# A change to a kernel

A Trainium2 kernel in raw Bass. Each change is traced through the code before it is run; then its result is given, and at the end why.

## The inputs

From the reference program:

~~~python
kernel_name = 'mk_adaln_d1_jaxref_r4_47b42b'
~~~

The reference program's inputs, by name, type and shape:

~~~text
L0_attn_input_: float32 [4, 512, 512]
L0_attn_in_proj_w: float32 [3136, 512]
L0_attn_conv1d_weight: float32 [2048, 1, 4]
L0_attn_conv1d_bias: float32 [2048]
L0_attn_z_bias: float32 [1024]
L0_attn_D: float32 [64]
L0_attn_out_proj_w: float32 [512, 1024]
L0_ffn_weight: float32 [512, 512]
L0_ffn_bias: float32 [512]
L0_c: float32 [4, 512]
L0_wmod: float32 [512, 3072]
~~~

## The kernel

This version passes the check below. Parts that the changes do not touch are left out, as marked.

~~~python
from contextlib import ExitStack
import concourse.bass as bass
from concourse import mybir
F32 = mybir.dt.float32
F32R = mybir.dt.float32r
ALU = mybir.AluOpType
ACT = mybir.ActivationFunctionType
P = 128
NB, L, D = 4, 512, 512
DI, NG, NS, NH = 1024, 8, 64, 64
HD = DI // NH
HG = NH // NG
KC = D // P
Q = 64
NC = L // Q
GP = NG // 2
U_TOK = 2 * Q
UPS = L // U_TOK
STEPS = GP * NB
NU = STEPS * UPS
NT = 6
KS = 4
BIG = 16384.0
DT_MAX = 87.0
EPS = 1e-5
R_NEG, R_POS, R_ALL = 64, 80, 84
class Step:
    def __init__(self, gp, b):
        self.gp, self.b = gp, b
    def n(self, per_step, off):
        return self.gp * (4 * per_step) + (per_step * self.b + off)
    def next(self):
        return Step(self.gp, self.b + 1) if self.b < 3 else Step(self.gp + 1, 0)
    def prev(self):
        return Step(self.gp, self.b - 1) if self.b else Step(self.gp - 1, 3)
    @property
    def par(self):
        return self.b % 2
def wait(eng, sem, count):
    if not isinstance(count, int) or count > 0:
        eng.wait_ge(sem, count)
class Shared:
    pass
def overlaid(nc, ctx, name, shape):
    with nc.sbuf_tensor(name, shape, F32R) as early:
        pass
    late = ctx.enter_context(nc.sbuf_tensor(name + "_place", shape, F32))
    return early, late
def adaln_kernel(nc, x, w_in, conv_w, conv_b, z_bias, d_skip, w_out, w_ffn, b_ffn, cond, w_mod, out):
    with ExitStack() as ctx:
        s = Shared()
        def sb(name, shape, dt=F32):
            return ctx.enter_context(nc.sbuf_tensor(name, shape, dt))
        s.bank = [ctx.enter_context(nc.psum_tensor(f"bank{i}", [P, 512], F32)) for i in range(6)]
        s.pair = ctx.enter_context(nc.psum_tensor("pair", [P, 2, 512], F32))
        s.bank += [s.pair[:, 0, :], s.pair[:, 1, :]]
        s.ident = sb("ident", [P, P])
# ... lines 58 to 69 left out
        s.d_y = [ctx.enter_context(nc.semaphore(f"d_y{t}")) for t in range(4)]
        s.d_x = [ctx.enter_context(nc.semaphore(f"d_x{t}")) for t in range(4)]
        s.y_d = nc.dram_tensor("y_scratch", (NG * P, NB * L), F32).ap()
        s.ea_d = nc.dram_tensor("ea_scratch", (NB * NH, L), F32).ap()
        s.dd_d = nc.dram_tensor("dd_scratch", (NB * NH, L), F32).ap()
        s.a_d = nc.dram_tensor("a_scratch", (2, NB * NH, L), F32).ap()
        s.na_d = nc.dram_tensor("na_scratch", (2, NB * NH, L), F32).ap()
        s.cd_d = nc.dram_tensor("cd_scratch", (NH, NB * NC), F32).ap()
        s.g_d = nc.dram_tensor("gate_scratch", (2, NB, D), F32).ap()
        with ExitStack() as main_ctx:
            def sbm(name, shape, dt=F32):
                return main_ctx.enter_context(nc.sbuf_tensor(name, shape, dt))
# ... lines 82 to 89 left out
def tile_rows(gp, t):
    if t < 2:
        return (2 * gp + t) * P
    if t < 4:
        return gp * P + (DI if t == 2 else DI + NG * NS)
    return (2 * gp + t - 4) * P + DI + 2 * NG * NS
def prologue(nc, s, x, w_in, conv_w, conv_b, z_bias, d_skip, cond, w_mod):
    with ExitStack() as ctx:
        def sb(name, shape, dt=F32):
            return ctx.enter_context(nc.sbuf_tensor("p_" + name, shape, dt))
        def sem(name):
            return ctx.enter_context(nc.semaphore("p_" + name))
# ... lines 102 to 111 left out
        rows, rabs, rsg = sb("rows", [NB, 2, D]), sb("rabs", [NB, 2, D]), sb("rsg", [NB, 2, D])
# ... lines 113 to 115 left out
        R_, E_, DEN, SV, TT_, PL, DT, TMP = [sb(f"a{i}", [P, 2, L]) for i in range(8)]
# ... lines 117 to 131 left out
        N_SMALL = 10 + 2
        A_SUM, A_END, A_LO, A_DD = 17, 18, 19, 21
        B_HI, B_EA, B_CD, B_WE, B_NEG = 1, 2, 3, 4, 5
        SEC = [1, 0, 4, 3, 2, 5]
        MOD, DTB, GATE, WB, WE = (s.bank[6], s.bank[2]), s.bank[0:2], s.bank[3:5], s.bank[5:7], (s.bank[7], s.bank[0])
# ... lines 137 to 141 left out
            def load_x(i):
                if i >= 4:
                    sp.wait_ge(ln_n, i - 3)
                sp.dma_start(xt[:, i % 4, :], xv[i]).then_inc(d_x[i % 4], 16)
            def load_section(n):
                if n >= 2:
                    sp.wait_ge(mod_pe, n - 1)
                sp.dma_start(wm[:, n % 2, :, :], wmv[:, :, SEC[n] * D:(SEC[n] + 1) * D]).then_inc(d_wm[n % 2], 16)
            def load_weights(t):
                if t >= 2:
                    sp.wait_ge(wt_pe, 2 * (t - 2) + 2)
                sp.dma_start(wraw[:, t % 2, :], w_in[tile_rows(0, t):tile_rows(0, t) + P, :]).then_inc(d_w[t % 2], 16)
# ... lines 154 to 190 left out
        def _(pool):
# ... lines 192 to 201 left out
            def low_part(n):
                b, k = n // KC, n % KC
                pool.wait_ge(h_act, n + 1)
                pool.tensor_tensor(s.h_lo[:, b, k, :], hf[:, n % 2, :], s.h_hi[:, b, k, :].bitcast(F32),
                                   ALU.subtract).then_inc(h_lo[0], 1)
# ... lines 207 to 253 left out
            def negate(pb):
                pool.wait_ge(a_act[pb], B_CD)
                pool.wait_ge(a_v[pb], A_LO)
                pool.tensor_scalar(PL[:, pb, :], SV[:, pb, :], -1.0, None, ALU.mult).then_inc(a_pool[pb], 1)
            def weights(n):
                t, w = n // 2, slice(2 * (n % 2), 2 * (n % 2) + 2)
                pool.wait_ge(w_act, n + 1)
                pool.tensor_tensor(s.w_lo[:, t, w, :], wst[:, n % 2, :].rearrange("p (k r) -> p k r", k=2),
                                   s.w_hi[:, t, w, :].bitcast(F32), ALU.subtract).then_inc(w_pool, 1)
# ... lines 263 to 269 left out
        def _(dve):
            dve.wait_ge(d_c, 16)
            dve.wait_ge(th_ready, 1)
            dve.scalar_tensor_tensor(out=sc4, in0=th4, scalar=1.0, in1=c4,
                                     op0=ALU.add, op1=ALU.mult).then_inc(sc_ready, 1)
            dve.wait_ge(sct_pe, 1)
            dve.tensor_scalar(scT[:, :, :], s.bank[4][:, 0:KC * NB].rearrange("p (k b) -> p k b", k=KC),
                              0.5, None, ALU.mult).then_inc(sct_ready, 1)
            def modulation(n):
                dve.wait_ge(mod_pe, n // 2 * 2 + 2)
                dve.tensor_scalar(s.mod_t[:, n, :, :],
                                  MOD[n // 2][:, n * KC * NB:(n + 1) * KC * NB].rearrange("p (k b) -> p k b", k=KC),
                                  1.0 - n % 2, None, ALU.add).then_inc(mod_ready, 1)
            def statistics(i):
                dve.wait_ge(d_x[i % 4], 16 * (i // 4 + 1))
                dve.bn_stats(st[:, i % 2, :], xt[:, i % 4, :]).then_inc(ln_bn, 1)
                dve.wait_ge(ln_bn, i + 1)
                if i >= 2:
                    dve.wait_ge(ln_rs, i - 1)
                    dve.wait_ge(ln_n, i - 1)
                dve.bn_aggr(mv[:, i % 2, :], st[:, i % 2, :]).then_inc(ln_st, 1)
            def normalize(i):
                dve.wait_ge(ln_rs, i + 1)
                if i >= 2:
                    dve.wait_ge(t_pe, i - 1)
                dve.tensor_scalar(xn[:, i % 2, :], xt[:, i % 4, :], mv[:, i % 2, 0:1], rstd[:, i % 2, 1:2],
                                  ALU.subtract, ALU.mult).then_inc(ln_n, 1)
            def low_part(n):
                b, k = n // KC, n % KC
                dve.wait_ge(h_act, n + 1)
                dve.tensor_tensor(s.h_lo[:, b, k, :], hf[:, n % 2, :], s.h_hi[:, b, k, :].bitcast(F32),
                                  ALU.subtract).then_inc(h_lo[1], 1)
# ... lines 302 to 315 left out
            dve.wait_ge(d_small, 16 * N_SMALL)
            dve.tensor_scalar(s.gpc[:, :, :], s.gpc[:, :, :], 0.5, None, ALU.mult).then_inc(gpc_half, 1)
            done = [0, 0]
            def link(pb, ins):
                done[pb] += 1
                ins.then_inc(a_v[pb], 1)
            def linked(pb):
                dve.wait_ge(a_v[pb], done[pb])
            def half_of(pb):
                return (t[:, pb, :] for t in (R_, E_, DEN, SV, TT_, PL, DT, TMP))
# ... lines 326 to 392 left out
            dve.wait_ge(gate_v, 2)
            dve.tensor_scalar(rsg[:, :, :], rsg[:, :, :], -1.0, None, ALU.add).then_inc(gate_v, 1)
            dve.tensor_scalar(rabs[:, :, :], rabs[:, :, :], 0.25, None, ALU.max).then_inc(gate_v, 1)
            dve.wait_ge(gate_v, 4)
            for n in range(2):
                dve.tensor_tensor(rows[:, n, :], rsg[:, n, :], rabs[:, n, :], ALU.mult).then_inc(gate_ready, 1)
        @block.scalar
        def _(act):
# ... lines 401 to 418 left out
            act.activation(wa_hi[:, :, 64:128], s.bank[5][:, 0:KC * NH].rearrange("p (k h) -> p k h", k=KC),
                           ACT.Copy).then_inc(wa_act, 1)
            act.wait_ge(mod_ready, 2)
            def make_h(n):
                b, k = n // KC, n % KC
                act.wait_ge(t_pe, 4 * b + 4)
                scale, bias = s.mod_t[:, 0, k, b:b + 1], s.mod_t[:, 1, k, b:b + 1]
                act.activation(s.h_hi[:, b, k, :], s.bank[4 * (b % 2) + k][:, :], ACT.Identity, scale=scale, bias=bias).then_inc(h_hi, 1)
                if n >= 2:
                    act.wait_ge(h_lo[n % 2], n // 2)
                act.activation(hf[:, n % 2, :], s.bank[4 * (b % 2) + k][:, :], ACT.Identity, scale=scale, bias=bias).then_inc(h_act, 1)
            def softplus_inputs(pb):
                act.wait_ge(a_v[pb], 1)
                act.activation(E_[:, pb, :], DTB[pb][:, :], ACT.Abs).then_inc(a_exp[pb], 1)
                act.wait_ge(a_exp[pb], 1)
                act.activation(E_[:, pb, :], E_[:, pb, :], ACT.Exp, scale=-1.0).then_inc(a_exp[pb], 1)
            def decays(pb):
                act.wait_ge(a_v[pb], A_SUM)
                act.activation(E_[:, pb, :].bitcast(F32R), PL[:, pb, :], ACT.Copy).then_inc(a_act[pb], 1)
                act.activation(TT_[:, pb, :], PL[:, pb, :], ACT.Exp).then_inc(a_act[pb], 1)
                act.activation(cde[:, pb, :], PL[:, pb, :].rearrange("p (c q) -> p c q", q=Q)[:, :, Q - 1], ACT.Exp)\
                   .then_inc(a_act[pb], 1)
                act.wait_ge(a_v[pb], A_END)
                act.activation(TMP[:, pb, :], TMP[:, pb, :], ACT.Exp).then_inc(a_act[pb], 1)
                act.wait_ge(a_act[pb], B_HI)
                act.activation(R_[:, pb, :], E_[:, pb, :], ACT.Copy, scale=-1.0).then_inc(a_act[pb], 1)
            def end_decays(pb):
                act.wait_ge(we_pe, pb + 1)
                for i in range(UPS):
                    act.activation(s.wend[:, :, 2 * pb:2 * pb + 2, i, :],
                                   WE[pb][:, i * P:(i + 1) * P].rearrange("p (q g h) -> p g q h", q=2, g=GP),
                                   ACT.Copy).then_inc(we_ev, 1)
            def weights(n):
                t, hh = n // 2, n % 2
                act.wait_ge(wt_pe, n + 1)
                act.activation(s.w_hi[:, t, 2 * hh:2 * hh + 2, :],
                               WB[hh][:, 0:2 * P].rearrange("p (k r) -> p k r", k=2), ACT.Copy)
                if n >= 2:
                    act.wait_ge(w_pool, n - 1)
                act.activation(wst[:, hh, :], WB[hh][:, 0:2 * P], ACT.Copy).then_inc(w_act, 1)
            for n in range(16):
                make_h(n)
# ... lines 461 to 463 left out
            for i in range(2):
                act.activation(s.R[:, i, :, :].rearrange("p q n -> p (q n)"), stage[:, :], ACT.Copy).then_inc(kcopy, 1)
                act.activation(s.Lm[:, i, :, :].rearrange("p q n -> p (q n)"), lstage[:, :], ACT.Copy).then_inc(kcopy, 1)
            for n in range(2 * NT):
                weights(n)
# ... lines 469 to 482 left out
            def section(n):
                pe.wait_ge(d_wm[n % 2], 16 * (n // 2 + 1))
                if n >= 2:
                    pe.wait_ge(mod_ready, 2)
                for m in range(KC):
                    for k in range(KC):
                        ins = pe.matmul(MOD[n // 2][:, (n * KC + m) * NB:(n * KC + m + 1) * NB],
                                        wm[:, n % 2, k, m * P:(m + 1) * P], scT[:, k, :],
                                        start=(k == 0), stop=(k == KC - 1))
                ins.then_inc(mod_pe, 1)
            def turn(i):
                b = i // 4
                pe.wait_ge(ln_n, i + 1)
                if i == 4:
                    pe.wait_ge(mod_ready, 2)
                    pe.wait_ge(wa_dve, 1)
                if b >= 2 and i % 4 == 0:
                    pe.wait_ge(h_act, 4 * (b - 1))
                for k in range(KC):
                    ins = pe.transpose(s.bank[4 * (b % 2) + k][:, (i % 4) * P:(i % 4 + 1) * P], xn[:, i % 2, k * P:(k + 1) * P],
                                       s.ident[:, :])
                ins.then_inc(t_pe, 1)
# ... lines 505 to 517 left out
            def end_decays(pb):
                pe.wait_ge(a_act[pb], B_WE)
                for i in range(UPS):
                    ins = pe.transpose(WE[pb][:, i * P:(i + 1) * P], TMP[:, pb, i * P:(i + 1) * P], s.ident[:, :])
                ins.then_inc(we_pe, 1)
# ... lines 523 to 574 left out
TILES, PART_AT, TILE_END = tile_order()
TILE_NO = {nt: k for k, nt in enumerate(TILES)}
CONVS = [sum(t < 4 for _, t in TILES[:k]) for k in range(len(TILES) + 1)]
CONV_LAG = {0: 1, 1: 2, 2: 1, 3: 2}
TANH_LAG = {0: 3, 1: 4, 2: 3, 3: 4, 4: 2, 5: 2}
SILU_LAG = {0: 4, 1: 4, 2: 4, 3: 5, 4: 2, 5: 3}
def due(slot, lag):
    return [k for k, end in TILE_END.items() if TILES[k][1] in lag and end + lag[TILES[k][1]] == slot + 8]
W_ORDER = [0, 1, 2, 3, 5, 4]
W_AT = {16 + 15: 0, 32: 1, 35: 2, 36: 3, 39: 4, 40: 5, 43: 6, 44: 7, 59: 8, 60: 9, 63: 10, 64: 11}
def piece_at(slot):
    gp, r = slot // 64, slot % 64
    if r == 0 and gp > 0:
        return (gp - 1) * 12 + 11
    if r in W_AT and gp < GP - 1:
        return gp * 12 + W_AT[r]
    return None
def main_part(nc, s, x, w_in, w_out, w_ffn):
    with ExitStack() as ctx:
        def sb(name, shape, dt=F32):
            return ctx.enter_context(nc.sbuf_tensor("m_" + name, shape, dt))
        def sem(name):
            return ctx.enter_context(nc.semaphore("m_" + name))
        wraw = sb("wraw", [P, 2, D])
        wst = sb("wst", [P, 2, 2 * P])
        cd = sb("cd", [P, GP, HG, NB * NC])
        cv = sb("cv", [P, 3, L])
        xs, gate = sb("xs", [P, 2, 2, L]), sb("gate", [P, 2, L])
        Bt = sb("Bt", [P, 2, L])
        Ct = sb("Ct", [P, 2, 2, L])
        ea, dd = sb("ea", [P, 2, 2, L]), sb("dd", [P, 2, L])
        M = sb("M", [P, 2, 2, HG * Q])
        Xp = sb("Xp", [P, 2, 2 * HG, 32])
        Xw = sb("Xw", [P, 2, HG * HD])
        BTs = sb("BTs", [P, P])
        S, S1 = sb("S", [P, 4, HG * HD]), sb("S1", [P, 2, HG * HD])
        y1 = sb("y1", [P, 2, 2, L])
        t1 = sb("t1", [P, 2, L])
        A, DB, XT, GB, YS = s.bank[0:3], s.bank[3], s.bank[4], s.bank[5], s.pair
        cd_ready, zeroed = sem("cd_ready"), sem("zeroed")
        rl_ready, ea_ready, wraw_ready = ([sem(f"{n}{i}") for i in range(2)] for n in ("rl_ready", "ea_ready", "wraw_ready"))
        dd_ready = sem("dd_ready")
        in_done, lin_done, tap_done, conv_done, tanh_done, silu_done = (
            sem(n) for n in ("in_done", "lin_done", "tap_done", "conv_done", "tanh_done", "silu_done"))
        d_done, exp_done, xt_done, xp_done, xw_done, bt_done, bt_read, g_done, m_done = (
            sem(n) for n in ("d_done", "exp_done", "xt_done", "xp_done", "xw_done", "bt_done", "bt_read", "g_done", "m_done"))
# ... lines 621 to 624 left out
        NOUT, NW = 8, 12
        TW_AT = {62: (0, 1, 2, 3), 63: (4, 5, 6, 7)}
# ... lines 627 to 633 left out
        LAST = STEPS - 1
        def tok(u):
            return slice((u % UPS) * U_TOK, (u % UPS + 1) * U_TOK)
        def chunk(u, c):
            first = (u % UPS) * U_TOK + c * Q
            return slice(first, first + Q)
        def n_new(u, c):
            return (u // UPS) * (NC - 1) + min(2 * (u % UPS) + c + 1, NC - 1)
        @block.sync
        def _(sp):
# ... lines 644 to 652 left out
            def load_decays(u):
                gp, b = u // (NB * UPS), u // UPS % NB
                for c in range(2):
                    first = R_POS + 2 * c
                    sp.dma_start(s.R[first:first + 2, u % 2, :, :].bitcast(F32).rearrange("r q (h s) -> r (q h) s", s=Q),
                                 a_v[:, b, gp, :, chunk(u, c)]).then_inc(rl_ready[u % 2], 16)
                for r in range(2):
                    first = R_NEG + HG * r
                    sp.dma_start(s.Lm[first:first + HG, u % 2, :, :].bitcast(F32),
                                 na_v[r, b, gp, :, :, tok(u)]).then_inc(rl_ready[u % 2], 16)
            def load_scales(n):
                for q in range(2):
                    for_heads = ea_v[n % NB, n // NB, q].unsqueeze(1).broadcast_to([HG, HD, L])
                    sp.dma_start(ea[:, n % 2, q, :], for_heads).then_inc(ea_ready[n % 2], 16)
            def load_skips(n):
                wait(sp, t1_done, 2 * n)
                for q in range(2):
                    for_heads = dd_v[n % NB, n // NB, q].unsqueeze(1).broadcast_to([HG, HD, L])
                    sp.dma_start(dd[:, q, :], for_heads).then_inc(dd_ready, 16)
            def load_weights(gp, i):
                t = W_ORDER[i]
                src = w_x[gp, t] if t < 2 else w_bc[t - 2, gp] if t < 4 else w_z[gp, t - 4]
                if gp > 1 or i >= 2:
                    sp.wait_ge(w_pe, (gp - 1) * 12 + 2 * (i - 2) + 2)
                sp.dma_start(wraw[:, i % 2, :], src).then_inc(wraw_ready[i % 2], 16)
            def store(n):
                sp.wait_ge(y_out, 2 * n + 2)
                sp.dma_start(y_v[n // NB][:, :, n % NB * L:(n % NB + 1) * L], t1[:, :, :]).then_inc(y_stored, 16)
            for q in range(2):
                sp.dma_start(cd[64 * q:64 * q + 64, :, :, :],
                             cd_v[q].unsqueeze(0).broadcast_to([NS, GP, HG, NB * NC])).then_inc(cd_ready, 16)
            load_decays(0)
            load_decays(1)
# ... lines 686 to 723 left out
        def _(pe):
            def project(k, part):
                n, t = TILES[k]
                if part == 0:
                    if n % NB == 0 and n >= NB:
                        pe.wait_ge(w_lo_done, (n // NB - 1) * 12 + 2 * W_ORDER.index(t) + 2)
                    wait(pe, silu_done, k - 2)
                for m in range(6 * part, 6 * part + 6):
                    kc, w, h = m // 3, (s.w_hi, s.w_hi, s.w_lo)[m % 3], (s.h_hi, s.h_lo, s.h_hi)[m % 3]
                    ins = pe.matmul(A[k % 3][:, :], w[:, t, kc, :], h[:, n % NB, kc, :], start=(m == 0), stop=(m == 11))
                if part == 1:
                    ins.then_inc(in_done, 1)
            def decay(u, q):
                if q == 0:
                    pe.wait_ge(rl_ready[u % 2], 64 * (u // 2 + 1))
                wait(pe, exp_done, 2 * u + q)
                pe.matmul(DB[:, :], s.Lm[:, u % 2, q, :], s.R[:, u % 2, q, :], start=True, stop=True).then_inc(d_done, 1)
            def turn_x(u):
                n = u // UPS
                if u % UPS == 0:
                    pe.wait_ge(silu_done, TILE_NO[n, 1] + 1)
                wait(pe, xp_done, u)
                for q in range(2):
                    ins = pe.transpose(XT[:, q * P:(q + 1) * P], xs[:, n % 2, q, tok(u)], s.ident[:, :])
                ins.then_inc(xt_done, 1)
            def turn_b(u):
                n = u // UPS
                if u % UPS == 0:
                    pe.wait_ge(silu_done, TILE_NO[n, 2] + 1)
                wait(pe, m_done, 2 * u)
                wait(pe, bt_read, u)
                pe.transpose(GB[:, P:2 * P], Bt[:, n % 2, tok(u)], s.ident[:, :]).then_inc(bt_done, 1)
            def offdiagonal(u):
                n = u // UPS
                wait(pe, y1_done, u)
                pe.wait_ge(s_new, n_new(u, 1))
                for c in range(2):
                    if u % UPS == 0 and c == 0:
                        continue
                    ins = pe.matmul(YS[:, c, P:2 * P], S[:, (2 * u + c - 1) % 4, :], Ct[:, n % 2, :, chunk(u, c)],
                                    start=True, stop=True)
                ins.then_inc(yo_done, 1)
            def states(u):
                if u > 0:
                    pe.wait_ge(s_new, n_new(u - 1, 1))
                pe.wait_ge(xw_done, u + 1)
                pe.wait_ge(bt_read, u + 1)
                for m in range(4):
                    for c in range(2 if u % UPS < UPS - 1 else 1):
                        half = slice(64 * c, 64 * c + 64)
                        ins = pe.matmul(YS[32 * m:32 * m + 32, c, 256:384], BTs[half, 32 * m:32 * m + 32], Xw[half, m // 2, :],
                                        start=True, stop=True)
                ins.then_inc(st_done, 1)
            def diagonal(u):
                pe.wait_ge(m_done, 2 * u + 2)
                pe.wait_ge(xp_done, u + 1)
                for q in range(2):
                    for e in range(2):
                        for j in range(4):
                            for c in range(2):
                                half, h = slice(64 * c, 64 * c + 64), 2 * j + e
                                ins = pe.matmul(YS[32 * j:32 * j + 32, c, q * Q:(q + 1) * Q], Xp[half, u % 2, HG * q + h, :],
                                                M[half, u % 2, q, h * Q:(h + 1) * Q], start=(e == 0), stop=(e == 1))
                ins.then_inc(yd_done, 1)
            def gram(u):
                n = u // UPS
                if u % UPS == 0:
                    pe.wait_ge(silu_done, TILE_NO[n, 3] + 1)
                pe.wait_ge(bt_read, u + 1)
                for m in range(4):
                    first = (u % UPS) * U_TOK + 32 * m
                    ins = pe.matmul(GB[32 * m:32 * m + 32, 0:P], Bt[:, n % 2, first:first + 32], Ct[:, n % 2, :, chunk(u, m // 2)],
                                    start=True, stop=True)
                ins.then_inc(g_done, 1)
            def weights(i):
                gp, t, half = i // 12, i % 12 // 2, i % 2
                if half == 0:
                    pe.wait_ge(wraw_ready[t % 2], gp * 48 + 16 * (t // 2 + 1))
                wait(pe, w_copied, i)
                for k in range(2):
                    ins = pe.transpose(XT[:, k * P:(k + 1) * P], wraw[:, t % 2, (2 * half + k) * P:(2 * half + k + 1) * P],
                                       s.ident[:, :])
                ins.then_inc(w_pe, 1)
            def tail_weights(n):
                r, hh = (n // 2, n % 2) if n < NOUT else (n - NOUT, 0)
                pe.wait_ge(raw_ready[r if n < NOUT else 4 + r], 16)
                if n < 2:
                    pe.wait_ge(silu_done, len(TILES))
                else:
                    pe.wait_ge(tw_dve, n - 1)
                for k in range(4):
                    src = raw_out[r][:, hh, k * P:(k + 1) * P] if n < NOUT else raw_lin[r][:, k, :]
                    ins = pe.transpose(A[n % 2][:, k * P:(k + 1) * P], src, s.ident[:, :])
                ins.then_inc(tw_pe, 1)
# ... lines 818 to 861 left out
        def _(act):
            def linear(k):
                n, t = TILES[k]
                gp, o = n // NB, t * (KS + 1)
                act.wait_ge(in_done, k + 1)
                wait(act, silu_done, k - 2)
                scale, bias = (s.gpc[:, gp, o + KS - 1:o + KS], s.gpc[:, gp, o + KS:o + KS + 1]) if t < 4 else (0.5, s.gpc[:, gp, 16 + t:17 + t])
                act.activation(cv[:, k % 3, :], A[k % 3][:, :], ACT.Identity, scale=scale, bias=bias).then_inc(lin_done, 1)
            def tanh(k):
                if TILES[k][1] < 4:
                    act.wait_ge(conv_done, CONVS[k + 1])
                else:
                    act.wait_ge(lin_done, k + 1)
                act.activation(A[k % 3][:, :], cv[:, k % 3, :], ACT.Tanh).then_inc(tanh_done, 1)
            def exponent(u, q):
                act.wait_ge(d_done, 2 * u + q + 1)
                wait(act, yd_done, u - 1)
                act.activation(M[:, u % 2, q, :], DB[:, :], ACT.Exp).then_inc(exp_done, 1)
            def spread(u):
                act.wait_ge(xt_done, u + 1)
                wait(act, yd_done, u - 1)
                wait(act, xw_done, u - 1)
                out = Xp[:, u % 2, :, :].rearrange("p (j e) (m d) -> p j (e m) d", e=2, d=HD)[:, :, 0:4:3, :]
                act.activation(out, XT[:, 0:2 * P].rearrange("p (j e d) -> p j e d", e=2, d=HD), ACT.Copy).then_inc(xp_done, 1)
            def copy_b(u):
                act.wait_ge(bt_done, u + 1)
                wait(act, st_done, u)
                act.activation(BTs[:, :], GB[:, P:2 * P], ACT.Copy).then_inc(bt_read, 1)
            def weights(i):
                t, half = W_ORDER[i % 12 // 2], i % 2
                act.wait_ge(w_pe, i + 1)
                wait(act, w_lo_done, i - 1)
                act.activation(s.w_hi[:, t, 2 * half:2 * half + 2, :], XT[:, 0:256].rearrange("p (k r) -> p k r", k=2), ACT.Copy)
                act.activation(wst[:, half, :], XT[:, 0:256], ACT.Copy).then_inc(w_copied, 1)
            def tail_weights(n):
                act.wait_ge(tw_pe, n + 1)
                src = A[n % 2][:, :].rearrange("p (k e) -> p k e", k=4)
                if n < NOUT:
                    r, hh = n // 2, n % 2
                    act.activation(s.h_hi[:, hh, :, r * P:(r + 1) * P], src, ACT.Copy).then_inc(tw_act, 1)
                else:
                    r = n - NOUT
                    act.activation(s.absw[:, :, r * P:(r + 1) * P], src, ACT.Abs).then_inc(tw_act, 1)
# ... lines 905 to 934 left out
        def _(dve):
            def convolve(k):
                t = TILES[k][1]
                gp = TILES[k][0] // NB
                dve.wait_ge(lin_done, k + 1)
                for tap in range(KS - 2, -1, -1):
                    lag, o = KS - 1 - tap, t * (KS + 1) + tap
                    if lag > 1:
                        dve.wait_ge(tap_done, 2 * CONVS[k] + lag - 1)
                    ins = dve.scalar_tensor_tensor(out=cv[:, k % 3, lag:], in0=A[k % 3][:, 0:L - lag],
                                                   scalar=s.gpc[:, gp, o:o + 1], in1=cv[:, k % 3, lag:],
                                                   op0=ALU.mult, op1=ALU.add)
                    ins.then_inc(conv_done if tap == 0 else tap_done, 1)
            def silu(k):
                n, t = TILES[k]
                dve.wait_ge(tanh_done, k + 1)
                if t < 2 and n >= 2:
                    dve.wait_ge(xt_done, UPS * (n - 1))
                    dve.wait_ge(t1_done, 2 * n - 2)
                if t == 2 and n >= 2:
                    dve.wait_ge(g_done, UPS * (n - 1))
                if t == 3 and n >= 2:
                    dve.wait_ge(yo_done, UPS * (n - 1))
                if t >= 4:
                    wait(dve, y_out, 2 * n)
                if t == 3:
                    for q in range(2):
                        rows = slice(64 * q, 64 * q + 64)
                        ins = dve.scalar_tensor_tensor(out=Ct[rows, n % 2, q, :], in0=A[k % 3][rows, :], scalar=1.0,
                                                       in1=cv[rows, k % 3, :], op0=ALU.add, op1=ALU.mult)
                    ins.then_inc(silu_done, 1)
                    return
                dst = (xs[:, n % 2, 0, :], xs[:, n % 2, 1, :], Bt[:, n % 2, :], None, gate[:, 0, :], gate[:, 1, :])[t]
                dve.scalar_tensor_tensor(out=dst, in0=A[k % 3][:, :], scalar=1.0, in1=cv[:, k % 3, :],
                                         op0=ALU.add, op1=ALU.mult).then_inc(silu_done, 1)
            def mix(u, q):
                dve.wait_ge(exp_done, 2 * u + q + 1)
                dve.wait_ge(g_done, u + 1)
                m = M[:, u % 2, q, :].rearrange("p (h s) -> p h s", s=Q)
                g = GB[:, q * Q:(q + 1) * Q].unsqueeze(1).broadcast_to([P, HG, Q])
                dve.tensor_tensor(m, m, g, ALU.mult).then_inc(m_done, 1)
            def collect(u):
                n, i = u // UPS, u % UPS
                dve.wait_ge(yd_done, u + 1)
                dve.wait_ge(yo_done, u + 1)
                first = 1 if i == 0 else 0
                dst, scale = (v[:, n % 2, :, tok(u)].rearrange("p q (c s) -> p c q s", c=2) for v in (y1, ea))
                own, off = (YS[:, :, k * P:(k + 1) * P].rearrange("p c (q s) -> p c q s", q=2) for k in range(2))
                if i == 0:
                    dve.wait_ge(ea_ready[n % 2], 32 * (n // 2 + 1))
                    wait(dve, y_out, 2 * n - 2)
                    dve.tensor_copy(dst[:, 0, :, :], own[:, 0, :, :])
                dve.tensor_tensor(dst[:, first:, :, :], off[:, first:, :, :], scale[:, first:, :, :], ALU.mult).then_inc(yo_scaled, 1)
                dve.wait_ge(yo_scaled, u + 1)
                dve.tensor_tensor(dst[:, first:, :, :], own[:, first:, :, :], dst[:, first:, :, :], ALU.add).then_inc(y1_done, 1)
            def update(u, c):
                n, w, m = u // UPS, 2 * (u % UPS) + c, 2 * u + c
                if w == NC - 1:
                    return
                dve.wait_ge(st_done, u + 1)
                wait(dve, yd_done, u)
                added = YS[:, c, 256:384]
                if w == 0:
                    dve.tensor_copy(S[:, m % 4, :], added).then_inc(s_new, 1)
                    return
                dve.wait_ge(s_part, n * (NC - 2) + w)
                dve.tensor_tensor(S[:, m % 4, :], S1[:, c, :], added, ALU.add).then_inc(s_new, 1)
            def tail_weights(n):
                dve.wait_ge(tw_act, n + 1)
                if n < NOUT:
                    r, hh = n // 2, n % 2
                    dve.tensor_tensor(s.h_hi[:, 2 + hh, :, r * P:(r + 1) * P],
                                      A[n % 2][:, :].rearrange("p (k e) -> p k e", k=4),
                                      s.h_hi[:, hh, :, r * P:(r + 1) * P].bitcast(F32), ALU.subtract).then_inc(tw_dve, 1)
                    return
                r = n - NOUT
                if r:
                    dve.wait_ge(tw_dve, n)
                dve.tensor_scalar(sgt, A[n % 2][:, :].rearrange("p (k e) -> p k e", k=4), 0.0, 2.0,
                                  ALU.is_ge, ALU.mult).then_inc(tw_half, 1)
                dve.wait_ge(tw_half, r + 1)
                dve.tensor_scalar(s.sign[:, :, r * P:(r + 1) * P], sgt, -1.0, None, ALU.add).then_inc(tw_dve, 1)
            dve.memset(Ct[:, :, :, :], 0.0)
            dve.memset(Xp[:, :, :, :], 0.0).then_inc(zeroed, 1)
            dve.wait_ge(zeroed, 1)
            convolve(0)
            convolve(1)
            silu(0)
            convolve(2)
            silu(1)
            convolve(3)
            silu(2)
            silu(3)
            for v in range(-2, NU):
                for sl in range(4):
# ... lines 1030 to 1044 left out
            for n in range(8, NW):
                tail_weights(n)
            dve.wait_ge(y1_done, NU)
            dve.wait_ge(t1_done, 2 * STEPS)
            dve.tensor_tensor(t1[:, :, :], t1[:, :, :], y1[:, LAST % 2, :, :], ALU.add).then_inc(t2_done, 2)
            dve.wait_ge(t2_done, 2 * STEPS)
            dve.wait_ge(silu_done, len(TILES))
            dve.tensor_tensor(t1[:, :, :], t1[:, :, :], gate[:, :, :], ALU.mult).then_inc(y_out, 2)
            dve.wait_ge(al_pe, 1)
            dve.tensor_scalar(s.alpha, A[0][:, :], 1.0 / D, None, ALU.mult).then_inc(al_done, 1)
        @block.gpsimd
        def _(pool):
            def weigh(u):
                n, i = u // UPS, u % UPS
                pool.wait_ge(xp_done, u + 1)
                wait(pool, st_done, u)
                src = Xp[:, u % 2, :, :].rearrange("p (j e) (m d) -> p j (e m) d", e=2, d=HD)[:, :, 0:4:3, :]
                w = s.wend[:, n // NB, n % NB, i, :].rearrange("p (j e) -> p j e", e=2).unsqueeze(3).broadcast_to([P, HG, 2, HD])
                pool.tensor_tensor(Xw[:, :, :].rearrange("p q (j e d) -> p (q j) e d", e=2, d=HD), src, w, ALU.mult).then_inc(xw_done, 1)
            def fade(u, c):
                n, b, gp = u // UPS, u // UPS % NB, u // (UPS * NB)
                w, m = 2 * (u % UPS) + c, 2 * u + c
                if w == 0 or w == NC - 1:
                    return
                pool.wait_ge(s_new, n * (NC - 1) + w)
                pool.tensor_tensor(S1[:, c, :].rearrange("p (h d) -> p h d", h=HG),
                                   S[:, (m - 1) % 4, :].rearrange("p (h d) -> p h d", h=HG),
                                   cd[:, gp, :, b * NC + w].unsqueeze(2).broadcast_to([P, HG, HD]), ALU.mult).then_inc(s_part, 1)
            def skip(n, q):
                if q == 0:
                    pool.wait_ge(silu_done, TILE_NO[n, 1] + 1)
                    pool.wait_ge(dd_ready, 32 * (n + 1))
                    wait(pool, y_stored, 16 * n)
                pool.tensor_tensor(t1[:, q, :], xs[:, n % 2, q, :], dd[:, q, :], ALU.mult).then_inc(t1_done, 1)
            def sum_up(n, q):
                if q == 0:
                    pool.wait_ge(y1_done, UPS * (n + 1))
                    pool.wait_ge(t1_done, 2 * n + 2)
                pool.tensor_tensor(t1[:, q, :], t1[:, q, :], y1[:, n % 2, q, :], ALU.add).then_inc(t2_done, 1)
            def gate_out(n, q):
                if q == 0:
                    pool.wait_ge(silu_done, TILE_NO[n, 4] + 1)
                pool.wait_ge(t2_done, 2 * n + q + 1)
                pool.tensor_tensor(t1[:, q, :], t1[:, q, :], gate[:, q, :], ALU.mult).then_inc(y_out, 1)
            def split(i):
                t, half = W_ORDER[i % 12 // 2], i % 2
                pool.wait_ge(w_copied, i + 1)
                pool.tensor_tensor(s.w_lo[:, t, 2 * half:2 * half + 2, :], wst[:, half, :].rearrange("p (k r) -> p k r", k=2),
                                   s.w_hi[:, t, 2 * half:2 * half + 2, :].bitcast(F32), ALU.subtract).then_inc(w_lo_done, 1)
# ... lines 1094 to 1118 left out
def load_tail_y(nc, s, sp, b, t):
    y_v = s.y_d.rearrange("(k p) (b t n) -> b t p k n", p=P, b=NB, t=L // P)
    sp.dma_start(s.yt[t].rearrange("p a (k n) -> p (a k) n", n=P), y_v[b, t]).then_inc(s.d_y[t], 16)
def load_tail_x(nc, s, sp, x, b, t):
    x_v = x.rearrange("b (t p) d -> b t p d", p=P)
    sp.dma_start(s.xt[t], x_v[b, t]).then_inc(s.d_x[t], 16)
def tail_part(nc, s, x, b_ffn, out):
    with ExitStack() as ctx:
        def sb(name, shape, dt=F32):
            return ctx.enter_context(nc.sbuf_tensor("t_" + name, shape, dt))
        def sem(name):
            return ctx.enter_context(nc.semaphore("t_" + name))
        KI, TT = DI // P, L // P
# ... lines 1132 to 1142 left out
        OB, TB, FB = s.bank[0:2], s.bank[2:4], s.bank[4:6]
        d_out = [sem(f"d_out{i}") for i in range(2)]
        d_g, konst = sem("d_g"), sem("konst")
        g_done = sem("g_done")
# ... lines 1147 to 1152 left out
        def run(eng, step):
            for b in range(NB):
                for t in range(TT):
                    step(Step(b, t))
        def is_last(st):
            return isinstance(st.gp, int) and st.gp == NB - 1 and st.b == TT - 1
        def yt_v(t):
            return s.yt[t].rearrange("p a (k n) -> p (a k) n", n=P)
        def gates_of(st):
            return 2 if isinstance(st.gp, int) and st.gp == 0 else 2 * NB
        def two_more(st):
            return not (isinstance(st.gp, int) and st.gp == NB - 1 and st.b >= TT - 2)
        def two_back(st):
            return not (isinstance(st.gp, int) and st.gp == 0 and st.b < 2)
        def is_first(st):
            return isinstance(st.gp, int) and st.gp == 0 and st.b == 0
# ... lines 1169 to 1171 left out
            def load(st):
                load_tail_y(nc, s, sp, st.gp, st.b)
                load_tail_x(nc, s, sp, x, st.gp, st.b)
            def store(st):
                sp.wait_ge(o_done, st.n(1, 1))
                sp.dma_start(o_v[st.gp, st.b], o[:, st.b % 2, :]).then_inc(d_out[st.b % 2], 16)
            def step(st):
                if not (isinstance(st.gp, int) and st.gp == NB - 1):
                    sp.wait_ge(ylo_done, st.n(1, 1))
                    sp.wait_ge(x2_done, st.n(1, 1))
                    load(Step(st.gp + 1, st.b))
                if not is_first(st):
                    store(st.prev())
# ... lines 1185 to 1189 left out
        def _(act):
            for b in range(NB):
                act.dma_start(ga[:, b, :], s.g_d[0, b:b + 1, :].broadcast_to([P, D])).then_inc(d_g, 16)
                act.dma_start(gb[:, b, :], s.g_d[1, b:b + 1, :].broadcast_to([P, D])).then_inc(d_g, 16)
            act.dma_start(bias[:, :], b_ffn.rearrange("(o n) -> o n", o=1).broadcast_to([P, D])).then_inc(d_g, 16)
            def split(st):
                act.wait_ge(s.d_y[st.b], st.gp * 16 + 16)
                wait(act, op_done, st.n(1, -1))
                act.activation(y_hi[:, st.b % 2, :, :], yt_v(st.b), ACT.Copy).then_inc(yhi_done, 1)
            def normalize(st):
                act.wait_ge(rs_done, st.n(1, 1))
                wait(act, tr_done, st.n(1, -1))
                act.activation(xn[:, st.b % 2, :], x2[:, st.b, :], ACT.Identity, scale=rstd[:, st.b % 2, 1:2],
                               bias=rstd[:, st.b % 2, 2:3]).then_inc(xn_done, 1)
# ... lines 1204 to 1224 left out
        def _(pool):
            pool.memset(half[:, :], -0.5).then_inc(konst, 1)
            pool.memset(eps[:, :], EPS).then_inc(konst, 1)
            def split(st):
                pool.wait_ge(yhi_done, st.n(1, 1))
                pool.tensor_tensor(y_lo[:, st.b % 2, :, :], yt_v(st.b), y_hi[:, st.b % 2, :, :].bitcast(F32),
                                   ALU.subtract).then_inc(ylo_done, 1)
            def scale_gates(b):
                pool.tensor_tensor(gsc[:, b, :], gb[:, b, :], s.alpha, ALU.mult).then_inc(g_done, 1)
                pool.tensor_tensor(gbias[:, b, :], gb[:, b, :], bias[:, :], ALU.mult).then_inc(g_done, 1)
            def step(st):
                pool.wait_ge(st_done, st.n(1, 1))
                pool.tensor_tensor(rstd[:, st.b % 2, 0:1], mv[:, st.b % 2, 1:2], eps[:, :], ALU.add).then_inc(eps_done, 1)
                pool.wait_ge(eps_done, st.n(1, 1))
                pool.tensor_tensor(rstd[:, st.b % 2, 1:2], rstd[:, st.b % 2, 0:1], half[:, :], ALU.pow).then_inc(pw_done, 1)
# ... lines 1240 to 1242 left out
                if two_more(st):
                    split(st.next().next())
                pool.wait_ge(g_done, gates_of(st))
                pool.wait_ge(x2_done, st.n(1, 1))
                wait(pool, o_done, st.n(1, -1))
                pool.tensor_tensor(f1[:, st.b % 2, :], x2[:, st.b, :], gbias[:, st.gp, :], ALU.add).then_inc(res_done, 1)
                if isinstance(st.gp, int) and st.gp == 0 and st.b < NB - 1:
                    scale_gates(st.b + 1)
# ... lines 1251 to 1257 left out
        def _(dve):
            def residual(st):
# ... lines 1260 to 1264 left out
                wait(dve, res_done, st.n(1, -3))
                dve.tensor_tensor(x2[:, st.b, :], att[:, st.b % 2, :], s.xt[st.b], ALU.add).then_inc(x2_done, 1)
                dve.wait_ge(x2_done, st.n(1, 1))
                dve.bn_stats(st_[:, st.b % 2, :], x2[:, st.b, :]).then_inc(bn_done, 1)
                dve.wait_ge(g_done, 2)
                dve.wait_ge(bn_done, st.n(1, 1))
                wait(dve, rs_done, st.n(1, -1))
                dve.bn_aggr(mv[:, st.b % 2, :], st_[:, st.b % 2, :]).then_inc(st_done, 1)
            def split(st):
                dve.wait_ge(hf_done, st.n(1, 1))
                wait(dve, ffn_done, st.n(1, -1))
                dve.wait_ge(hhi_done, st.n(1, 1))
                dve.tensor_tensor(h_lo[:, st.b % 2, :, :], hf[:, st.b % 2, :, :], h_hi[:, st.b % 2, :, :].bitcast(F32),
                                  ALU.subtract).then_inc(hlo_done, 1)
            def finish(st):
                dve.wait_ge(g_done, gates_of(st))
                dve.wait_ge(ffn_done, st.n(1, 1))
                if st.b >= 2:
                    dve.wait_ge(d_out[st.b % 2], st.gp * 32 + 16)
                elif not (isinstance(st.gp, int) and st.gp == 0):
                    dve.wait_ge(d_out[st.b % 2], st.gp * 32)
                dve.tensor_tensor(o[:, st.b % 2, :], FB[st.b % 2][:, :], gsc[:, st.gp, :], ALU.mult).then_inc(f1_done, 1)
                dve.wait_ge(f1_done, st.n(1, 1))
                dve.wait_ge(res_done, st.n(1, 1))
                dve.tensor_tensor(o[:, st.b % 2, :], o[:, st.b % 2, :], f1[:, st.b % 2, :], ALU.add).then_inc(o_done, 1)
            def step(st):
                residual(st)
                if two_back(st):
                    finish(st.prev().prev())
                if not is_first(st):
                    split(st.prev())
# ... lines 1296 to 1302 left out
            def project(st):
                pe.wait_ge(ylo_done, st.n(1, 1))
                wait(pe, gated, st.n(1, -1))
                i = st.b % 2
                for k in range(KI):
                    for n, (y, w) in enumerate(((y_hi, s.wo_hi), (y_lo, s.wo_hi), (y_hi, s.wo_lo))):
                        ins = pe.matmul(OB[i][:, :], y[:, i, k, :], w[k], start=(k == 0 and n == 0),
                                        stop=(k == KI - 1 and n == 2))
                ins.then_inc(op_done, 1)
            def turn(st):
                i = st.b % 2
                pe.wait_ge(xn_done, st.n(1, 1))
                wait(pe, hf_done, st.n(1, -1))
                for k in range(KC):
                    ins = pe.transpose(TB[i][:, k * P:(k + 1) * P], xn[:, i, k * P:(k + 1) * P], s.ident[:, :])
                ins.then_inc(tr_done, 1)
            def linear(st):
                i = st.b % 2
                pe.wait_ge(hlo_done, st.n(1, 1))
                wait(pe, f1_done, st.n(1, -1))
                for k in range(KC):
                    for n, h in enumerate((h_hi, h_lo)):
                        ins = pe.matmul(FB[i][:, :], h[:, i, k, :], s.sign[:, k, :], start=(k == 0 and n == 0),
                                        stop=(k == KC - 1 and n == 1))
                ins.then_inc(ffn_done, 1)
            def step(st):
                if not is_last(st):
                    project(st.next())
                turn(st)
                if not is_first(st):
                    linear(st.prev())
# ... lines 1334 to 1336 left out
_INS = ['L0_attn_input_', 'L0_attn_in_proj_w', 'L0_attn_conv1d_weight', 'L0_attn_conv1d_bias', 'L0_attn_z_bias',
        'L0_attn_D', 'L0_attn_out_proj_w', 'L0_ffn_weight', 'L0_ffn_bias', 'L0_c', 'L0_wmod']
_OUTS = [((NB, L, D), 'float32')]
def kernel(**inputs):
# ... lines 1341 to 1346 left out
    for name in _INS:
        a = _np.ascontiguousarray(inputs[name])
        arrays[f"in_{name}_dram"] = a
        args[name] = nc.dram_tensor(f"in_{name}_dram", a.shape, _mybir.dt.from_np(a.dtype), kind="ExternalInput").ap()
    for i, (shape, dtype) in enumerate(_OUTS):
        dt = _mybir.dt.from_np(_np.dtype(dtype))
        out = nc.dram_tensor(f"out_{i}_dram", shape, dt, kind="ExternalOutput").ap()
# ... lines 1354 to 1360 left out
~~~

## The check

Each version is built for the chip and then run in the instruction-level simulator with its race detector on. The run must end, and the outputs must be finite and agree with the reference within bounds. A version can fail by a data race, a semaphore race, a deadlock, NaN or inf, wrong values, a read of memory that it has not written, or a refusal by the build. The simulator fills memory that was never written with NaN and refuses most reads of bytes that still belong to an earlier tile. The race detector takes semaphore waits and drains, with what follows from them, as order. Queue order serves between TensorE's matmuls and transposes, except in the row-tile case below; on another engine it does not order a compute instruction's write after an earlier compute instruction's read, whatever the distance. It also counts as data races, when nothing orders them, two engines on one PSUM bank and 32-partition quadrant, reads included; two matmuls from different row tiles of one tiling mode into one bank and quadrant; and two Pool instructions in which different Q7 cores both read or both write the same 16 partitions, the cores being counted from each operand's start partition. A wait on an engine's compute instruction covers its earlier compute instructions. Most reads of SBUF or PSUM bytes last written under another tensor's name are refused, padding included.

## Change 1, to the kernel above

~~~diff
--- before.py
+++ after.py
@@ -601,7 +601,7 @@
         cv = sb("cv", [P, 3, L])
         xs, gate = sb("xs", [P, 2, 2, L]), sb("gate", [P, 2, L])
         Bt = sb("Bt", [P, 2, L])
-        Ct = sb("Ct", [P, 2, 2, L])
+        Ct = sb("Ct", [P, 2, L])
         ea, dd = sb("ea", [P, 2, 2, L]), sb("dd", [P, 2, L])
         M = sb("M", [P, 2, 2, HG * Q])
         Xp = sb("Xp", [P, 2, 2 * HG, 32])
@@ -750,18 +750,21 @@
                 n = u // UPS
                 if u % UPS == 0:
                     pe.wait_ge(silu_done, TILE_NO[n, 2] + 1)
-                wait(pe, m_done, 2 * u)
                 wait(pe, bt_read, u)
-                pe.transpose(GB[:, P:2 * P], Bt[:, n % 2, tok(u)], s.ident[:, :]).then_inc(bt_done, 1)
+                pe.transpose(GB[:, 0:P], Bt[:, n % 2, tok(u)], s.ident[:, :]).then_inc(bt_done, 1)
             def offdiagonal(u):
                 n = u // UPS
                 wait(pe, y1_done, u)
                 pe.wait_ge(s_new, n_new(u, 1))
+                pe.wait_ge(m_done, 2 * u + 2)
                 for c in range(2):
                     if u % UPS == 0 and c == 0:
                         continue
-                    ins = pe.matmul(YS[:, c, P:2 * P], S[:, (2 * u + c - 1) % 4, :], Ct[:, n % 2, :, chunk(u, c)],
-                                    start=True, stop=True)
+                    for j in range(4):
+                        for q in range(2):
+                            group, strip = slice(64 * q, 64 * q + 64), slice(32 * j, 32 * j + 32)
+                            ins = pe.matmul(YS[strip, q, P + Q * c:P + Q * c + Q], S[group, (2 * u + c - 1) % 4, strip],
+                                            Ct[group, n % 2, chunk(u, c)], start=True, stop=True)
                 ins.then_inc(yo_done, 1)
             def states(u):
                 if u > 0:
@@ -792,8 +795,10 @@
                 pe.wait_ge(bt_read, u + 1)
                 for m in range(4):
                     first = (u % UPS) * U_TOK + 32 * m
-                    ins = pe.matmul(GB[32 * m:32 * m + 32, 0:P], Bt[:, n % 2, first:first + 32], Ct[:, n % 2, :, chunk(u, m // 2)],
-                                    start=True, stop=True)
+                    for q in range(2):
+                        group = slice(64 * q, 64 * q + 64)
+                        ins = pe.matmul(YS[32 * m:32 * m + 32, q, 384:384 + Q], Bt[group, n % 2, first:first + 32],
+                                        Ct[group, n % 2, chunk(u, m // 2)], start=True, stop=True)
                 ins.then_inc(g_done, 1)
             def weights(i):
                 gp, t, half = i // 12, i % 12 // 2, i % 2
@@ -886,7 +891,7 @@
             def copy_b(u):
                 act.wait_ge(bt_done, u + 1)
                 wait(act, st_done, u)
-                act.activation(BTs[:, :], GB[:, P:2 * P], ACT.Copy).then_inc(bt_read, 1)
+                act.activation(BTs[:, :], GB[:, 0:P], ACT.Copy).then_inc(bt_read, 1)
             def weights(i):
                 t, half = W_ORDER[i % 12 // 2], i % 2
                 act.wait_ge(w_pe, i + 1)
@@ -957,29 +962,24 @@
                     dve.wait_ge(yo_done, UPS * (n - 1))
                 if t >= 4:
                     wait(dve, y_out, 2 * n)
-                if t == 3:
-                    for q in range(2):
-                        rows = slice(64 * q, 64 * q + 64)
-                        ins = dve.scalar_tensor_tensor(out=Ct[rows, n % 2, q, :], in0=A[k % 3][rows, :], scalar=1.0,
-                                                       in1=cv[rows, k % 3, :], op0=ALU.add, op1=ALU.mult)
-                    ins.then_inc(silu_done, 1)
-                    return
-                dst = (xs[:, n % 2, 0, :], xs[:, n % 2, 1, :], Bt[:, n % 2, :], None, gate[:, 0, :], gate[:, 1, :])[t]
+                dst = (xs[:, n % 2, 0, :], xs[:, n % 2, 1, :], Bt[:, n % 2, :], Ct[:, n % 2, :], gate[:, 0, :], gate[:, 1, :])[t]
                 dve.scalar_tensor_tensor(out=dst, in0=A[k % 3][:, :], scalar=1.0, in1=cv[:, k % 3, :],
                                          op0=ALU.add, op1=ALU.mult).then_inc(silu_done, 1)
             def mix(u, q):
                 dve.wait_ge(exp_done, 2 * u + q + 1)
                 dve.wait_ge(g_done, u + 1)
                 m = M[:, u % 2, q, :].rearrange("p (h s) -> p h s", s=Q)
-                g = GB[:, q * Q:(q + 1) * Q].unsqueeze(1).broadcast_to([P, HG, Q])
+                g = YS[:, q, 384:384 + Q].unsqueeze(1).broadcast_to([P, HG, Q])
                 dve.tensor_tensor(m, m, g, ALU.mult).then_inc(m_done, 1)
             def collect(u):
                 n, i = u // UPS, u % UPS
                 dve.wait_ge(yd_done, u + 1)
                 dve.wait_ge(yo_done, u + 1)
+                dve.wait_ge(g_done, min(u + 2, NU))
                 first = 1 if i == 0 else 0
                 dst, scale = (v[:, n % 2, :, tok(u)].rearrange("p q (c s) -> p c q s", c=2) for v in (y1, ea))
-                own, off = (YS[:, :, k * P:(k + 1) * P].rearrange("p c (q s) -> p c q s", q=2) for k in range(2))
+                own = YS[:, :, 0:P].rearrange("p c (q s) -> p c q s", q=2)
+                off = YS[:, :, P:2 * P].rearrange("p q (c s) -> p c q s", c=2)
                 if i == 0:
                     dve.wait_ge(ea_ready[n % 2], 32 * (n // 2 + 1))
                     wait(dve, y_out, 2 * n - 2)
@@ -993,6 +993,7 @@
                     return
                 dve.wait_ge(st_done, u + 1)
                 wait(dve, yd_done, u)
+                dve.wait_ge(g_done, u + 1)
                 added = YS[:, c, 256:384]
                 if w == 0:
                     dve.tensor_copy(S[:, m % 4, :], added).then_inc(s_new, 1)
@@ -1014,7 +1015,6 @@
                                   ALU.is_ge, ALU.mult).then_inc(tw_half, 1)
                 dve.wait_ge(tw_half, r + 1)
                 dve.tensor_scalar(s.sign[:, :, r * P:(r + 1) * P], sgt, -1.0, None, ALU.add).then_inc(tw_dve, 1)
-            dve.memset(Ct[:, :, :, :], 0.0)
             dve.memset(Xp[:, :, :, :], 0.0).then_inc(zeroed, 1)
             dve.wait_ge(zeroed, 1)
             convolve(0)
~~~

### Trace

1. The hunks in order.
 - `Ct` shrinks from `[P, 2, 2, L]` to `[P, 2, L]`, and the zero plane per group goes.
 - `turn_b` loses `wait(pe, m_done, 2 * u)` and writes `GB[:, 0:P]`, bank 5.
 - `offdiagonal` gains `m_done >= 2u+2`. It is cut into K=64, M=32 matmuls into `YS[strip, q, P+Q*c:...]`, banks 6 and 7.
 - `gram` moves from `GB[:, 0:P]` to `YS[..., q, 384:448]`, K=64.
 - `copy_b` reads `GB[:, 0:P]`.
 - `silu` writes t=3 as one instruction.
 - `mix` reads `YS[:, q, 384:448]`.
 - `collect` gains `g_done >= min(u+2, NU)` and a new `off` view.
 - `update` gains `g_done >= u+1`.
 - The `Ct` memset goes.

2. `Ct`. The C tile has group 0 on partitions 0-63 and group 1 on 64-127. The old form copied each half into its plane and left the rest zero, so a K=128 contraction kept the groups apart. The new form contracts only `group`. Is any byte of `Ct` read unwritten? `silu` t=3 writes `Ct[:, n % 2, :]`, all 128 partitions and all 512 columns, and `gram` waits for `silu_done` at `TILE_NO[n, 3] + 1`. The zeros are no longer needed. The removed memset carried no increment; `zeroed` still follows the `Xp` memset. Closed.

3. Reuse of `Ct`. At n=2, `silu` waits `yo_done >= 4`. Gram(3) also reads slot 0. Offdiagonal(3) waits `m_done >= 8`, mix(3,·) waits `g_done >= 4`, so `yo_done` 4 implies that gram(3) ended. The last offdiagonal matmul carries the increment, and a wait on it covers the earlier ones.

4. Values of `offdiagonal`. Old: out[m, q*64+s] = sum over p of `S[p, m] * Ct[p, q, s]`, nonzero only for rows of group q. New: for j and q, out rows 32j..32j+31 take `S[group, slot, strip]` (64x32) against `Ct[group, n%2, chunk]` (64x64). It lands at `YS[strip, q, 128+64c+s]`. The view `"p q (c s) -> p c q s"` reads back [c, q, s] at q*512 + 128 + 64c + s. These agree. For u=0, c=0 is skipped; `first=1` keeps `collect` off the c=0 columns. For u=5, both c run: 16 matmuls. Slot index `(2u+c-1) % 4` is unchanged.

5. Values of `gram`. m=0..3 gives tokens 32m of the unit; chunk m//2. Out row 32m+i, bank q, columns 384..447. `mix(u, q)` reads `YS[:, q, 384:448]`, shape [128, 64], broadcast over 8 heads. This is the old `GB[:, q*64:...]` content. Columns per bank: diagonal 0-127, offdiagonal 128-255, states 256-383, gram 384-447. All are disjoint and inside 512.

6. Row tiles. The Trainium skill's PSUM page says two TensorE writes from different row tiles into one bank and quadrant collide. Could q=0 and q=1 meet? Offdiagonal and gram: rows starting at 64q write bank 6+q. States and diagonal: `half` starting at 64c writes bank 6+c. So row tile 0 writes only bank 6 and row tile 64 only bank 7, across all four functions. Had offdiagonal kept bank c for group q, it would collide; the layout change avoids it. Output starts 0/32/64/96 with M=32 match those of `states`. Operands of each matmul share their start partition.

7. Accumulation bits. New `start=True` matmuls clear bits of bank x quadrant. The only group open across matmuls is diagonal's e=0, e=1, and both lie inside one call of `diagonal`. No gram or offdiagonal matmul is issued in between; matmuls finish in program order. Data of other columns is not cleared. Closed.

8. Bank 5 after the change. Writers: `turn_b` on PE. Reader: `copy_b` on ACT. Turn_b(u) waits `bt_read >= u`, copy_b(u) waits `bt_done >= u+1`. `mix` no longer touches it, so the dropped `m_done` wait has no reader left to protect in `GB`. `BTs` is still guarded by `st_done >= u`.

9. What else hung on the dropped wait? Gram(u) must not overwrite columns 384-447 under mix(u-1). Offdiagonal(u-1) waits `m_done >= 2u`, and diagonal(u-1) does also. Either one ahead of gram(u) on PE closes it. The PE issue order is left out (lines 818 to 861), so only the printed waits can show it.

10. What order do the printed waits fit? Update(u) waits `st_done >= u+1` and `yd_done >= u`: diagonal(u-1) may follow states(u). Offdiagonal(u) waits `y1_done >= u` and is the only PE function that waits on `y1_done`, so states(u+1) behind offdiagonal(u) stays off collect(u-1). That gives offdiagonal(u), states(u+1), diagonal(u), with gram(u+1) behind states(u+1), since update now also waits `g_done >= u+1`. The extra wait `g_done >= u+2` in collect(u) fits gram(u+1) behind diagonal(u).

11. Bank conflicts under that order, u=4. Offdiagonal(4) starts after y1_done 4 (collect 3), s_new through update(4), and m_done 10 (mix 4). States(5), diagonal(4) and gram(5) follow. DVE readers: update(5) waits st_done 6, yd_done 5, g_done 6, so all three are finished. Collect(4) waits yd_done 5, yo_done 5, g_done 6. Mix(5) waits g_done 6. The next PE writer in banks 6 and 7 is offdiagonal(5), which waits for update(5), collect(4) and mix(5). No overlap remains.

12. If gram(u+1) instead preceded diagonal(u), mix(u+1)'s `g_done` wait would not cover diagonal(u) in banks 6/7. Then collect's added wait would be redundant. No printed line shows such an order; it stays open.

13. First and last trips. Gram(0) and update(0,0): g_done 1 is needed, and update(0,0) waits for it. At u=3, update(3,1) returns with no read. At u=4, update(4,0) waits g_done 5. Last: NU=64, collect(63) waits `min(65, 64)` = 64, reachable. Offdiagonal(63) waits m_done 128, the total.

14. Deadlock. Offdiagonal(u) now needs mix(u), thus exponent(u,1) and decay(u,1). Decay(u,1) must be ahead of offdiagonal(u) on PE; the printed lines do not show it. Exponent(u) needs only `yd_done >= u-1`, which is earlier. Collect(u) needs gram(u+1), which needs `bt_read >= u+2`, thus copy_b(u+1) with `st_done >= u+1`: earlier work. At u=3, gram(4) needs silu of tile (1,3), on the DVE queue; it must stand before collect(3). Silu of t>=4 waits `y_out`, which needs collect(3), but t=3 does not. Silu (1,3) has no wait on collect. No cycle shows in the printed waits.

15. DVE operands. `mix` has one PSUM input (`YS`) and one SBUF input (`M`). `collect` pairs `off` with `ea`, and `own` with `dst`: one PSUM tensor each. The `off` view has three free dims with strides 64, 512, 1, as many dims as before. Writes go to SBUF. The single t=3 instruction starts both operands at partition 0. Legal.

16. Weighing. Values, row tiles, bits, initial contents and operands close. The riskiest new access is mix's read of `YS[:, q, 384:448]` beside PE writes to banks 6 and 7. `pe.wait_ge(m_done, 2 * u + 2)` in offdiagonal closes it, given the order that the waits fit. What remains is the unseen issue order: a deadlock if decay follows offdiagonal. The forecast is a pass.

Verdict before the run: it passes the check (chance of passing: 77 in 100).

### Result

The version passed the check. It also gave the right result on a Trainium2 chip.

## Why change 1 passed

A near version failed with a data race:

~~~text
PsumBankConflict: PSUM bank conflict (core 0): DVE READ(pair) and the earlier PE WRITE(pair) both use PSUM bank 6, partitions 0-31, and nothing orders them: the earlier instruction is PE instruction #304 and engine DVE is only synchronized with PE instructions through #303.
Prior Instruction I-1621 :  PE Matmult wait:S[m_bt_read]>=1 out=[dt.float32@pair_set+384:[[1024, 32], [1, 64]]] in=[dt.float32@m_Ct_set:[[1024, 64], [1, 64]], dt.float32@m_Bt_set:[[1024, 64], [1, 32]]] start_tensor_calc=True stop_tensor_calc=True tile_size=(64, 32) tile_position=(0, 0) 
[cut]
~~~

From that version to this one:

~~~diff
--- before.py
+++ after.py
@@ -976,4 +976,5 @@
                 dve.wait_ge(yd_done, u + 1)
                 dve.wait_ge(yo_done, u + 1)
+                dve.wait_ge(g_done, min(u + 2, NU))
                 first = 1 if i == 0 else 0
                 dst, scale = (v[:, n % 2, :, tok(u)].rearrange("p q (c s) -> p c q s", c=2) for v in (y1, ea))
@@ -993,4 +994,5 @@
                 dve.wait_ge(st_done, u + 1)
                 wait(dve, yd_done, u)
+                dve.wait_ge(g_done, u + 1)
                 added = YS[:, c, 256:384]
                 if w == 0:
~~~

Banks 6 and 7 (`YS`) now hold `gram` output beside the state columns. The easiest break is `update`: it reads `YS[:, c, 256:384]` while `gram` writes columns 384 to 447 of the same bank. The bytes are disjoint, but the check's rule counts two engines on one PSUM bank and quadrant as a race. The line that keeps it right is `dve.wait_ge(g_done, u + 1)` in `update`.

The near version lacks it. Its message names a PE write at `pair_set+384` with `S[m_bt_read]>=1`, which is the first matmul of `gram(0)`, PE #304. DVE is synchronized only through #303, likely the last matmul of `states(0)`, reached by `st_done`. The message does not name the DVE reader. The code leaves `update(0, 0)`: bank 6 means c=0, `mix(0, ...)` waits for `g_done` itself, and `collect(0)` needs `yd_done` 1, hence `m_done` 2, hence that `mix`.

The other added wait, `min(u + 2, NU)` in `collect`, likely covers the same conflict with `gram(u + 1)`, if that is issued behind `diagonal(u)`; removing it alone was not run. In the kernel before the change `gram` wrote `GB`, bank 5, so `update` could not meet it. The layout also keeps row tile 0 in bank 6 and row tile 64 in bank 7.

The trace in hindsight. The forecast was right. Steps 10 and 11 decided it: they put `gram` behind `states` and give `update(5)` the wait `g_done` 6. The message fits that order for unit 0.

Step 7, "The only group open across matmuls is diagonal's", is false beyond banks 6 and 7: `project` accumulates 12 matmuls in `A`. Step 14, "needs only `yd_done >= u-1`", is false: `exponent` also waits `d_done >= 2u+q+1`.

Step 16 ranks `mix`'s read as riskiest, though `mix` already had its `g_done` wait; the near run broke at a read that, by the printed waits, can only be `update(0, 0)`'s.

Steps 9 to 12 and 14 rested on a PE order inferred from waits, with the issue loop left out. The pass settles the doubts about a race and a deadlock in the simulator; the chip run gave the right result.

To carry over. When a matmul output moves into a PSUM bank that already holds other results, check every other engine's read of that bank and quadrant, including disjoint columns, for a wait that covers the moved write.
